# A change to a kernel

A Trainium2 kernel in raw Bass. Each change is traced through the code before it is run; then its result is given, and at the end why.

## The inputs

From the reference program:

~~~python
kernel_name = 'mk_sandwich_d1_jaxref_r8_a56e11'
_drawn_inputs = setup_inputs
def setup_inputs(seed: int=0):
    np.random.seed(seed)
    _w = jnp.asarray
    def _L0_attn_setup():
        import jax, jax.numpy as jnp
        import numpy as np
        DIM = 128
        BATCH = 4
        SEQ = 512
        key = jax.random.key(seed)
        ks = jax.random.split(key, 5)
        s = 1.0 / np.sqrt(DIM)
        x = jax.random.normal(ks[0], (BATCH, SEQ, DIM), dtype=jnp.float32)
        W_in = jax.random.uniform(ks[1], (DIM, DIM), jnp.float32, -s, s)
        b_in = jax.random.uniform(ks[2], (DIM,), jnp.float32, -s, s)
        W_out = jax.random.uniform(ks[3], (DIM, DIM), jnp.float32, -s, s)
        b_out = jax.random.uniform(ks[4], (DIM,), jnp.float32, -s, s)
        decay = jnp.float32(0.25)
        mix = jnp.float32(0.5)
        return {'x': x, 'W_in': W_in, 'b_in': b_in, 'W_out': W_out, 'b_out': b_out, 'decay': decay, 'mix': mix}
    _L0_attn_in = _L0_attn_setup()
    def _L0_ffn_setup():
        import jax, jax.numpy as jnp
        import numpy as np
        E = 8
        TOPK = 2
        D = 128
        F = 512
        B, S = (2, 64)
        def _gmm(x, W, expert_onehot):
            return jnp.einsum('te,td,edf->tf', expert_onehot, x, W)
        key = jax.random.key(seed)
        k1, k2, k3, k4, k5 = jax.random.split(key, 5)
        scale_d = 1.0 / np.sqrt(D)
        scale_f = 1.0 / np.sqrt(F)
        return {'inputs': jax.random.normal(k1, (B, S, D), jnp.float32), 'gate_kernel': jax.random.normal(k2, (D, E), jnp.float32) * scale_d, 'w0': jax.random.normal(k3, (E, D, F), jnp.float32) * scale_d, 'w1': jax.random.normal(k4, (E, D, F), jnp.float32) * scale_d, 'wo': jax.random.normal(k5, (E, F, D), jnp.float32) * scale_f}
    _L0_ffn_in = _L0_ffn_setup()
    _d = {'L0_attn_x': _L0_attn_in['x'], 'L0_attn_W_in': _L0_attn_in['W_in'], 'L0_attn_b_in': _L0_attn_in['b_in'], 'L0_attn_W_out': _L0_attn_in['W_out'], 'L0_attn_b_out': _L0_attn_in['b_out'], 'L0_attn_decay': _L0_attn_in['decay'], 'L0_attn_mix': _L0_attn_in['mix'], 'L0_ffn_gate_kernel': _L0_ffn_in['gate_kernel'], 'L0_ffn_w0': _L0_ffn_in['w0'], 'L0_ffn_w1': _L0_ffn_in['w1'], 'L0_ffn_wo': _L0_ffn_in['wo']}
    _x0 = _d['L0_attn_x']
    _d['L0_attn_x'] = jax.random.normal(jax.random.fold_in(jax.random.key(seed), 1), (8, 512, 128), dtype=_x0.dtype)
    del _x0
    return _d
def setup_inputs(seed=0):
    import zlib
    import numpy as np
    out = dict(_drawn_inputs(seed))
    spreads = {}
    factors = {}
    for name, (base, spread) in spreads.items():
        noise = np.random.default_rng([zlib.crc32(name.encode()), seed]).standard_normal(out[name].shape)
        drawn = base * np.exp(spread * noise) if base else spread * noise
        out[name] = jnp.asarray(drawn.astype(out[name].dtype))
    for name, factor in factors.items():
        out[name] = (out[name] * factor).astype(out[name].dtype)
    return out
~~~

## The kernel

This version passes the check below. Parts that the changes do not touch are left out, as marked.

~~~python
from contextlib import ExitStack
import concourse.bass as bass
from concourse import mybir
F32 = mybir.dt.float32
BF16 = mybir.dt.bfloat16
I32 = mybir.dt.int32
U32 = mybir.dt.uint32
ALU = mybir.AluOpType
ACT = mybir.ActivationFunctionType
AX = mybir.AxisListType
P = 128
B, S, D = 8, 512, 128
E, F, K = 8, 512, 2
T = B * S
G = S // P
FC = F // P
EPS = 1e-5
REGION = T + P
ROW = D + 3
TILES = T * K // P + E - 1
SPARE = TILES - T * K // P
# ... lines 22 to 24 left out
BIAS_ROWS = 96
# ... lines 26 to 36 left out
ROWS = 3
REST = 5
X_LOADS = 5
PAIRS = 4
# ... lines 41 to 46 stand in the diff
RANK_AT, TOTAL_AT, EARLY_AT = G * E, 2 * G * E, 2 * G * E + E
GROUPS = ((0, 2), (2, 4), (4, 6), (6, 7), (7, 8))
SD_GROUPS = ((0, 2), (2, 4), (4, 6), (6, 7), (7, 8))
def sandwich_kernel(nc, x_in, x_turned_in, w_in_turned_in, b_in_in, w_out_in, b_out_in, decay_in, mix_in,
                    gate_in, w0_in, w1_in, wo_in, out):
    ctx = ExitStack()
    with ctx:
        def sb(name, shape, dt=F32):
            return ctx.enter_context(nc.sbuf_tensor("sb_" + name, shape, dt))
        def sem(name):
            return ctx.enter_context(nc.semaphore(name))
        def pair(name, shape, dt=F32):
            return [sb(f"{name}{n}", shape, dt) for n in range(2)]
        expert_rows = nc.dram_tensor("expert_rows", [E * REGION + SPARE * P, ROW], F32)
# ... lines 61 to 64 left out
        w_out_wide = sb("w_out_wide", [P, WIDE])
        gate_w = sb("gate_w", [P, Z_WIDE])
        wide = sb("wide", [P, D + Z_WIDE])
        fold = wide[:, 0:WIDE]
        b_in = sb("b_in", [P, 1])
        b_col = sb("b_col", [P, 1])
        b_cols = sb("b_cols", [P, BIAS_ROWS])
        b_rows = sb("b_rows", [BIAS_ROWS, WIDE])
        b_part = [sb(f"b_part{n}", [BIAS_ROWS, WIDE], BF16) for n in range(3)]
        b_parts = sb("b_parts", [BIAS_ROWS, WIDE], BF16)
        b_rest, b_rest2 = (sb(n, [BIAS_ROWS, WIDE]) for n in ("b_rest", "b_rest2"))
        w_out = sb("w_out", [P, D])
        decay = sb("decay", [P, 1])
        mix = sb("mix", [P, 1])
# ... lines 79 to 84 left out
        ones_f = sb("ones_f", [P, P])
# ... lines 86 to 97 left out
        pad_row = sb("pad_row", [P, ROW])
# ... lines 99 to 174 left out
        bank = [ctx.enter_context(nc.psum_tensor(f"bank{n}", [P, 512], F32)) for n in range(8)]
        p_l1, p_l2 = bank[1:3]
        p_xeT = bank[0][:, 0:P]
        p_y = bank[4:6]
        p_gates, p_w_wide = bank[6][:, 0:Z_WIDE], bank[7][:, 0:WIDE]
# ... lines 180 to 186 stand in the diff
            half = p_halves(b)[j // (G // 2)]
            return half[:, j % (G // 2) * WIDE:(j % (G // 2) + 1) * WIDE]
        p_choice = bank[3]
        p_rank, p_total = p_choice[:, RANK_AT:TOTAL_AT], p_choice[:, TOTAL_AT:EARLY_AT]
# ... lines 191 to 197 stand in the diff
        s_gate_ps, s_gate_c, s_fold_ps, s_fold, s_split = (sem(n) for n in (
            "gate_ps", "gate_c", "fold_ps", "fold", "bias_split"))
        s_apart = sem("waited_apart")
        names_a = ("stats1 mv1 sd1 rs1 z_ps zs logits z_kept z_scaled turned_ps shifted mixed "
                   "hidden_ps hidden states attn_ps mean1 nm3 stats2 mv2 attn_square sd2 rs2 x1 "
                   "mean_square sd3 rs3 xn2 top8 gap choice onehot taken total tags "
                   "rank_ps place4 place count late2 late3 late_rs2 late_rs3")
        a = {n: sem("a_" + n) for n in names_a.split()}
        s_sent = [sem(f"rows_sent{n}") for n in range(ROWS)]
        rest = {n: sem("rest_" + n) for n in "stats mv sd rs mean".split()}
        s_early_sent = sem("early_rows_sent")
        s_spare, s_pads = sem("spare_rows"), sem("pads")
        s_b, s_table = sem("table_step"), sem("table")
        names_c = ("w0_now w1_now xeT_ps xeT l1_ps l2_ps silu gated y_ps y not_first y_pair "
                   "tanh signed y_weight")
        c = {n: sem("c_" + n) for n in names_c.split()}
        s_rows_in = [sem(f"tile_in{n}") for n in range(RING)]
        s_y_sent = [sem(f"y_sent{n}") for n in range(Y_SLOTS)]
        names_d = "out_end m stats mv sd rs nm normed normed_here normed_end out"
        d = {n: sem("d_" + n) for n in names_d.split()}
        s_pairs_in = [sem(f"pairs_in{n}") for n in range(len(GROUPS))]
        s_half_in = [sem(f"half_in{n}") for n in range(2)]
        s_out = sem("out_written")
# ... lines 221 to 234 left out
        def x_wide(b, j):
            return x[:, b * G + j, 0:WIDE]
        def z_tile(b, j):
            return x[:, b * G + j, WIDE:X_ROW]
# ... lines 239 to 242 left out
        def wait_logits(eng, b):
            eng.wait_ge(*((a["logits"], b + 1) if b < 2 else (a["z_kept"], b - 1)))
# ... lines 245 to 253 left out
        def batch_at(t, ahead):
            b, odd = divmod(t + ahead, STEP)
            return b + 1 if odd == 0 and FIRST_IN_SLOTS <= b + 1 < B else None
        block = ctx.enter_context(nc.Block())
        @block.sync
        def _(sp):
            tokens = x_in.rearrange("b (j p) d -> p (b j) d", p=P)
            def load_x(n, first, end):
                sp.dma_start(x[:, first * G:end * G, 0:D],
                             tokens[:, first * G:end * G]).then_inc(s_x[n], 16)
            def load_w(n, w):
                sp.dma_start(w_raw[:, n * WCOLS:(n + 1) * WCOLS].rearrange(
                    "p (e f) -> p e f", e=E), w.rearrange("e d f -> d e f")
                             ).then_inc(s_w_in[n], 16)
            def load_turned(n, first, end):
                sp.dma_start(x_turned[:, first * S:end * S],
                             x_turned_in[:, first * S:end * S]).then_inc(s_turned[n], 16)
            load_x(0, 0, 1)
            load_turned(0, 0, 1)
# ... lines 273 to 287 stand in the diff
                return sp.value_load(tile_row_i[0:1, t:t + 1], min_val=0,
                                     max_val=E * REGION + (SPARE - 1) * P)
            def load_tile(t, first):
                sp.dma_start(taken_rows[:, t % RING, :],
                             expert_rows[bass.ds(first, P), :]).then_inc(s_rows_in[t % RING], 16)
            for p in range(PHASES + 1):
                if p == PHASES:
                    sp.wait_ge(a["count"], B)
                    for e in range(E):
                        first = sp.value_load(pad_start_i[0:1, e:e + 1], min_val=e * REGION,
# ... lines 298 to 303 stand in the diff
                    sp.wait_ge(s_early_sent, EARLY_SENDS)
                for b in range(max(0, p - ROWS + 1), p + 1):
                    sp.wait_ge(s_sent[b % ROWS], sent_by(b))
                if p == PHASES:
                    sp.wait_ge(s_pads, 16 * E)
                    sp.wait_ge(s_spare, 16 * SPARE)
                for t in tiles_of_phase(p):
                    wait(sp, c["y_weight"], (t - RING) // PAIRS + 1)
                    wait(sp, c["xeT"], t - RING + 1)
                    load_tile(t, row_of_first if t == first_tile(p) else first_row(t))
            def wait_sent(tiles):
                for n in range(Y_SLOTS):
                    sp.wait_ge(s_y_sent[n], 16 * len(range(n, tiles, Y_SLOTS)))
            pairs = pair_rows[:].rearrange("(b p n) d -> p b (n d)", b=B, p=P)
            results = out.rearrange("b (j p) d -> p b j d", p=P)
            def load_pairs(g):
                first, end = GROUPS[g]
                sp.dma_start(pairs_of(first, end).rearrange("p (b n) -> p b n", b=end - first),
                             pairs[:, first:end]).then_inc(s_pairs_in[g], 16)
            def load_half(n):
                cols = pair_cols // 2
                first = pairs_in[B - 1][:, n * cols:(n + 1) * cols]
                sp.dma_start(first, pairs[:, B - 1, n * cols:(n + 1) * cols]
                             ).then_inc(s_half_in[n], 16)
            def write_out(g):
                first, end = GROUPS[g]
                sp.dma_start(results[:, first:end],
                             x[:, first * G:end * G, 0:D].rearrange("p (b j) d -> p b j d", j=G)
                             ).then_inc(s_out, 16)
            def write_half(n):
                sp.dma_start(results[:, B - 1, 2 * n:2 * n + 2],
# ... lines 335 to 341 left out
            sp.wait_ge(d["out"], 2)
# ... lines 343 to 346 left out
            sp.wait_ge(s_half_in[1], 16)
            sp.wait_ge(d["out"], 5)
            write_out(3)
            sp.wait_ge(d["out"], 6)
            write_out(1)
            sp.wait_ge(d["out"], 7)
            write_out(2)
            sp.wait_ge(d["out_end"], 1)
            write_half(1)
            sp.wait_ge(d["out_end"], 2)
            write_half(0)
            sp.wait_ge(s_out, 16 * (len(GROUPS) + 1))
        @block.gpsimd
        def _(pool):
# ... lines 361 to 363 left out
            pool.memset(ones_f[:], 1.0)
            pool.memset(ones_b[:], 1.0)
            pool.memset(pad_row[:], 0.0).then_inc(s_pool_step, 1)
            pool.wait_ge(s_pool_step, 1)
            pool.affine_select(out=ident, in_=ident, compare_op=ALU.not_equal, fill=1.0,
                               base=0, pattern=[[-1, P]], channel_multiplier=1)
            pool.affine_select(out=wide[:, 0:D], in_=wide[:, 0:D], compare_op=ALU.not_equal,
                               fill=1.0 - 1.0 / D, base=0, pattern=[[-1, P]],
                               channel_multiplier=1)
            pool.affine_select(out=before_b[:], in_=before_b[:], compare_op=ALU.is_gt, fill=0.0,
                               base=0, pattern=[[1, P]], channel_multiplier=-1)
            pool.memset(pad_row[:, D:D + 1], float(NO_PAIR))
            pool.iota(expert_i[:], pattern=[[1, E]], base=0, channel_multiplier=0)
            pool.iota(token2_i[:].rearrange("p (b j) -> p b j", b=B),
# ... lines 378 to 387 stand in the diff
                                   ALU.add).then_inc(a[f"late{k}"], 1)
                pool.wait_ge(a[f"late{k}"], late + 1)
                pool.tensor_tensor(rs[:], sd[:], minus_half[:].broadcast_to([P, G]),
                                   ALU.pow).then_inc(a[f"late_rs{k}"], 1)
            def rest_power():
                pool.wait_ge(rest["mv"], 1)
                pool.tensor_tensor(rest_sd[:], rest_mv[:, :, 1],
                                   eps[:].broadcast_to([P, (B - REST) * G]),
                                   ALU.add).then_inc(rest["sd"], 1)
                pool.wait_ge(rest["sd"], 1)
                pool.tensor_tensor(rest_rs[:], rest_sd[:],
                                   minus_half[:].broadcast_to([P, (B - REST) * G]),
                                   ALU.pow).then_inc(rest["rs"], 1)
            def split_bias():
                pool.wait_ge(s_const, 1)
                pool.wait_ge(s_fold, 1)
                pool.tensor_copy(b_part[0][:], b_rows[:]).then_inc(s_split, 1)
                pool.wait_ge(s_split, 1)
                pool.tensor_tensor(b_rest[:], b_rows[:], b_part[0][:],
                                   ALU.subtract).then_inc(s_split, 1)
                pool.wait_ge(s_split, 2)
                pool.tensor_copy(b_part[1][:], b_rest[:]).then_inc(s_split, 1)
                pool.wait_ge(s_split, 3)
                pool.tensor_tensor(b_rest2[:], b_rest[:], b_part[1][:],
                                   ALU.subtract).then_inc(s_split, 1)
                pool.wait_ge(s_split, 4)
                pool.tensor_copy(b_part[2][:], b_rest2[:]).then_inc(s_split, 1)
                pool.wait_ge(s_split, 5)
                for n in range(3):
                    last = pool.tensor_copy(b_parts[32 * n:32 * n + 1, :],
                                            b_part[n][32 * n:32 * n + 1, :])
                last.then_inc(s_split, 1)
            def send_row(b, n):
                if not is_batch(b):
                    return
                j, k = n // K, n % K
                if n == 0:
# ... lines 425 to 428 left out
                pool.indirect_dma_start(
                    expert_rows[:, :],
# ... lines 431 to 457 left out
            def one_over_sd(g, first, end):
                pool.wait_ge(d["mv"], end)
                pool.tensor_tensor(
                    sd4[:, first * G:end * G], mv4[:, first * G:end * G, 1],
                    eps[:].broadcast_to([P, (end - first) * G]), ALU.add).then_inc(d["sd"], 1)
                pool.wait_ge(d["sd"], g + 1)
                pool.tensor_tensor(
                    rs4[:, first * G:end * G], sd4[:, first * G:end * G],
                    minus_half[:].broadcast_to([P, (end - first) * G]),
# ... lines 467 to 482 left out
            one_over_sd(3, *SD_GROUPS[3])
# ... lines 484 to 494 stand in the diff
            def root1(b):
                act.wait_ge(a["mv1"], b + 1)
                act.activation(sd1[b][:], mv1[b][:, :, 1], ACT.Sqrt,
                               bias=eps[:]).then_inc(a["sd1"], 1)
# ... lines 499 to 508 stand in the diff
                    last = act.activation(rows_of_half(b, h)[:, :, D:X_ROW], z_of_half(b, h),
                                          ACT.Copy)
                last.then_inc(a["z_kept"], 1)
# ... lines 512 to 522 left out
            def root3(b):
                act.wait_ge(a["mean_square"], b + 1)
                act.activation(sd3[b % 2][:], mean_square[b % 2][:], ACT.Sqrt,
                               bias=eps[:]).then_inc(a["sd3"], 1)
            def mean_of_x(b):
                act.wait_ge(a["mv1"], b + 1)
                act.activation(mean1[b][:], mv1[b][:, :, 0], ACT.Copy,
                               scale=-D ** -0.5).then_inc(a["mean1"], 1)
            def rest_means():
                act.wait_ge(rest["mv"], 1)
                act.activation(rest_mean[:], rest_mv[:, :, 0], ACT.Copy,
                               scale=-D ** -0.5).then_inc(rest["mean"], 1)
            def squares(b, first, end):
                if b < REST:
                    means, at = mean1[b], 0
                else:
                    means, at = rest_mean, (b - REST) * G
                if first == 0:
                    act.wait_ge(a["x1"], b + 1)
                    act.wait_ge(*((a["mean1"], b + 1) if b < REST else (rest["mean"], 1)))
                    wait(act, a["mean_square"], b)
                    wait(act, a["late_rs3"], b - ROOT3 - 1)
                for j in range(first, end):
                    last = act.activation(square[:, j, :], x_tile(b, j), ACT.Square, scale=D ** -0.5,
                                          bias=means[:, at + j:at + j + 1],
                                          accum_out=mean_square[b % 2][:, j:j + 1])
                if end == G:
                    last.then_inc(a["mean_square"], 1)
            def scale_z(b, first, end):
# ... lines 552 to 555 left out
                if first == 0:
                    act.wait_ge(*((a["rs1"], b + 1) if b < REST else (rest["rs"], 1)))
                    act.wait_ge(a["z_kept"], b - 1)
                for j in range(first, end):
                    last = act.activation(z_tile(b, j), z_tile(b, j), ACT.Copy,
# ... lines 561 to 563 left out
            def shift(b):
                act.wait_ge(s_const, 2)
                act.wait_ge(a["turned_ps"], b - TURNED_FROM + 1)
                act.activation(shifted[b % 2][:, 1:S], p_turned[:, 0:S - 1], ACT.Copy,
                               scale=one_minus_mix[:]).then_inc(a["shifted"], 1)
            def relu(b):
                if b < TURNED_FROM:
                    act.wait_ge(a["hidden_ps"], b + 1)
                else:
                    act.wait_ge(a["mixed"], b - TURNED_FROM + 1)
                act.activation(hidden[b % 2], p_mixed[:] if b < TURNED_FROM else mixed[b % 2],
                               ACT.Relu, bias=b_in[:]).then_inc(a["hidden"], 1)
            def normalise3(b, first, end):
                n, to = b % 2, row[b % ROWS]
                if first == 0:
# ... lines 579 to 582 left out
                    act.activation(to[:, :, D], token2_f[:, b * G:(b + 1) * G], ACT.Copy)
                    act.wait_ge(a["nm3"], b + 1)
                for j in range(first, end):
                    act.activation(to[:, j, 0:D], x_tile(b, j), ACT.Identity,
                                   scale=rs3[n][:, j:j + 1],
                                   bias=nm3[n][:, j:j + 1]).then_inc(a["xn2"], 1)
            def a_slot(t, part):
# ... lines 590 to 593 left out
                if part == 0:
                    if to_shift[0] is not None:
                        shift(to_shift[0])
                    if to_relu[0] is not None and to_relu[0] > FIRST_IN_SLOTS:
# ... lines 598 to 602 left out
                    if squares_next is not None:
                        squares(squares_next, 2, 3)
# ... lines 605 to 624 left out
            def first_part(t):
                if is_tile(t):
                    act.wait_ge(c["xeT_ps"], t + 1)
                    act.activation(xeT[t % 2][:], p_xeT, ACT.Copy).then_inc(c["xeT"], 1)
            def gate_curve(t):
                if is_tile(t):
                    act.wait_ge(c["l1_ps"], t + 1)
                    act.activation(silu[t % 2][:], p_l1[:], ACT.Silu).then_inc(c["silu"], 1)
            chunks = {}
            def chunk_of(t):
                if not is_tile(t):
                    return
                if t == 0:
                    act.wait_ge(s_w_in[0], 16)
                for p in range(PHASES + 1):
                    if t == first_tile(p):
                        act.wait_ge(s_table, p + 1)
                chunks[t] = act.value_load(tile_chunk_i[0:1, t:t + 1], min_val=0,
                                           max_val=(E - 1) * FC)
            def fetch_w0(t):
                if not is_tile(t):
                    return
                act.activation(w0_now[t % 2][:].rearrange("p (c f) -> p c f", f=D),
                               w_raw_chunks[:, bass.ds(chunks[t], FC), :],
                               ACT.Copy).then_inc(c["w0_now"], 1)
            def take_y(t):
                if is_tile(t):
# ... lines 652 to 656 left out
                    act.activation(y_rows[t % Y_SLOTS][:], p_y[t % 2][:, 0:D], ACT.Copy,
# ... lines 658 to 681 left out
            def normalise_last():
                act.wait_ge(d["nm"], len(SD_GROUPS))
                for n in range((B - 1) * G, (B - 1) * G + G // 2):
# ... lines 685 to 696 stand in the diff
            root1(2)
            mean_of_x(0)
# ... lines 699 to 726 stand in the diff
            for k, s, t in slots():
                first_part(t)
# ... lines 729 to 735 left out
                chunk_of(t + 1)
# ... lines 737 to 755 left out
        def _(dve):
# ... lines 757 to 761 left out
            dve.memset(b_parts[:], 0.0)
# ... lines 763 to 767 left out
            def constants():
                dve.wait_ge(s_pool_const, 1)
                dve.tensor_scalar(region_b[:], expert_i[:], float(REGION), None, ALU.mult)
# ... lines 771 to 780 stand in the diff
                dve.tensor_scalar(band_part[:], ident_wide[:, 0:P + 1], one_minus_mix[:], None,
                                  ALU.mult).then_inc(s_band, 1)
                dve.wait_ge(s_band, 1)
# ... lines 784 to 789 stand in the diff
                                  ALU.mult)
            def mean_var(k, b, mv, of):
                wait_apart(dve, a[f"stats{k}"], b + 1 - (ROOT2 if k == 2 else 0))
                n = b % len(mv)
                for j in range(G):
                    last = dve.bn_aggr(mv[n][:, j, :], of[n][:, j, :])
# ... lines 796 to 809 left out
            def scale_half(b, h):
                rs = rs1[b][:, 2 * h:2 * h + 2, None].broadcast_to([P, 2, D])
                if b < 2:
                    dve.wait_ge(a["z_ps"], 2 * b + h + 1)
                    of = z_of_half(b, h)[:, :, E:]
                else:
                    dve.wait_ge(a["z_kept"], b - 1)
                    of = rows_of_half(b, h)[:, :, WIDE:]
                dve.tensor_tensor(rows_of_half(b, h)[:, :, WIDE:], of, rs,
                                  ALU.mult).then_inc(a["zs"], 1)
# ... lines 820 to 823 left out
            def keep_logits(b):
                for h in range(2):
                    last = dve.tensor_copy(rows_of_half(b, h)[:, :, D:WIDE],
# ... lines 827 to 854 left out
            def residual(b):
# ... lines 856 to 861 left out
                last.then_inc(a["x1"], 1)
            def offset3(b):
# ... lines 864 to 869 left out
                dve.scalar_tensor_tensor(out=nm3[b % 2][:], in0=means, scalar=-1.0,
                                         in1=rs3[b % 2][:], op0=ALU.mult,
                                         op1=ALU.mult).then_inc(a["nm3"], 1)
            def top(b):
                n = b % 2
                wait_apart(dve, a["x1"], b + 1)
# ... lines 876 to 903 left out
            def tags(b):
                n, to = b % 2, row[b % ROWS]
# ... lines 906 to 911 left out
                dve.tensor_tensor(to[:, :, D + 2], gap[n][:], rs3[n][:],
                                  ALU.mult).then_inc(a["tags"], 1)
            def put(b):
                n = b % 2
                dve.wait_ge(a["rank_ps"], b + 1)
                dve.tensor_tensor(
                    place4[n][:].rearrange("p k j e -> p k (j e)"),
                    onehot[n][:].rearrange("p k j e -> p k (j e)"),
                    p_rank[:, None, :].broadcast_to([P, K, G * E]),
                    ALU.mult).then_inc(a["place4"], 1)
                if b == 1:
                    dve.tensor_scalar(early_i[:], p_early,
                                      0.0, None, ALU.add)
                elif b == B - 3:
                    dve.tensor_scalar(count5_i[:], p_total,
                                      float(P - 1), None, ALU.add)
                elif b == B - 2:
                    dve.tensor_scalar(count6_i[:], p_total,
                                      float(P - 1), None, ALU.add)
                elif b == B - 1:
                    dve.tensor_tensor(pad_start_i[:], p_total,
                                      region_f[:], ALU.add)
                dve.tensor_scalar(count_i[n][:], p_total,
                                  float(P - 1 if b == B - 1 else 0), None,
                                  ALU.add).then_inc(a["count"], 1)
                dve.wait_ge(a["place4"], b + 1)
                with nc.allow_low_precision("whole numbers below 2 ** 24"):
                    dve.tensor_reduce(place[b % ROWS][:], place4[n][:], axis=AX.X,
                                      op=ALU.add).then_inc(a["place"], 1)
# ... lines 941 to 1018 left out
                done["last"] = signal(dve.tensor_copy(first_c[:, 0:E], used[:, 0:E]))
# ... lines 1020 to 1106 left out
                done["last"] = signal(dve.tensor_scalar(last_c[:, 2 * E:], tiles_i[:], float(P),
                                                        None, ALU.mult))
# ... lines 1109 to 1174 left out
            def times_gate_curve(t):
                if is_tile(t):
                    dve.wait_ge(c["silu"], t + 1)
                    dve.wait_ge(c["l2_ps"], t + 1)
                    dve.tensor_tensor(gated[t % 2][:], p_l2[:], silu[t % 2][:],
                                      ALU.mult).then_inc(c["gated"], 1)
            chunks = {}
            def chunk_of(t):
                if not is_tile(t):
                    return
                if t == 0:
                    dve.wait_ge(s_w_in[1], 16)
                for p in range(PHASES + 1):
                    if t == first_tile(p):
                        dve.wait_ge(s_table, p + 1)
                chunks[t] = dve.value_load(tile_chunk_i[0:1, t:t + 1], min_val=0,
                                           max_val=(E - 1) * FC)
            def fetch_w1(t):
                if not is_tile(t):
                    return
                dve.tensor_copy(w1_now[t % 2][:].rearrange("p (c f) -> p c f", f=D),
                                w_raw_chunks[:, bass.ds(chunks[t] + W_CHUNKS, FC), :]).then_inc(c["w1_now"], 1)
            def pairs_of_tiles(t):
# ... lines 1198 to 1213 left out
                dve.scalar_tensor_tensor(
                    out=signed[:, 0:n], in0=not_first[:, 0:n], scalar=-0.5,
                    in1=tanh_gap[group % 2][:, 0:n], op0=ALU.add,
                    op1=ALU.mult).then_inc(c["signed"], 1)
# ... lines 1218 to 1244 left out
            def offset(g):
                first, end = SD_GROUPS[g]
                dve.wait_ge(d["rs"], g + 1)
                dve.scalar_tensor_tensor(out=nm4[:, first * G:end * G],
                                         in0=mv4[:, first * G:end * G, 0], scalar=-1.0,
                                         in1=rs4[:, first * G:end * G], op0=ALU.mult,
                                         op1=ALU.mult).then_inc(d["nm"], 1)
            def normalise4(g, b, first, end):
                dve.wait_ge(d["nm"], g + 1)
                for n in range(b * G + first, b * G + end):
                    last = dve.tensor_scalar(sums(n), sums(n), rs4[:, n:n + 1], nm4[:, n:n + 1],
                                             ALU.mult, ALU.add)
# ... lines 1257 to 1283 left out
            def start1(b):
                sums1(b)
                mean_var(1, b, mv1, stats1)
            def start2(b):
                sums2(b)
# ... lines 1289 to 1299 stand in the diff
            start1(2)
            residual(0)
            top(0)
            choice(0)
            choose(0)
            offset3(0)
# ... lines 1306 to 1313 stand in the diff
            choose(1)
            offset3(1)
            put(1)
            tags(1)
            scan(2)
            scale_z(3)
# ... lines 1320 to 1338 stand in the diff
                elif t == 2:
                    use_tiles(1)
# ... lines 1341 to 1348 left out
                chunk_of(t + 1)
                times_gate_curve(t - 1)
                fetch_w1(t + 1)
# ... lines 1352 to 1417 left out
        def _(pe):
            pe.wait_ge(s_pool_step, 1)
            def fold_gates():
                pe.wait_ge(s_gate_w, 16 * 2)
# ... lines 1422 to 1428 stand in the diff
                          stop=True).then_inc(s_fold_ps, 1)
            def times_folded(b):
                if b == 0:
# ... lines 1432 to 1439 stand in the diff
                        at = (b * G + 2 * h + j) * P
                        last = pe.matmul(p_z(b)[h][:, j * Z_WIDE:(j + 1) * Z_WIDE],
                                         x_turned[:, at:at + P], wide[:, D:], start=True,
                                         stop=True)
                    last.then_inc(a["z_ps"], 1)
            def mix_and_turn(b):
                if b == 0:
                    pe.wait_ge(s_band, 2)
                else:
                    pe.wait_ge(a["hidden"], b)
                pe.matmul(p_mixed[:], zero_b[:], ones_b[0:1, None, :].broadcast_to([1, G, P]),
                          start=True, stop=False)
                for j in range(G):
                    if j % 2 == 0:
                        pe.wait_ge(a["zs"], 2 * b + j // 2 + 1)
                    n = P + 1 if j < G - 1 else P
                    last = pe.matmul(p_mixed[:, j * P:j * P + n], z_tile(b, j), band[:, 0:n],
                                     start=False, stop=(j == G - 1))
                last.then_inc(a["hidden_ps"], 1)
            def turn(b):
                pe.wait_ge(a["z_scaled"], b - TURNED_FROM + 1)
                pe.wait_ge(a["x1"], b)
                for j in range(G):
                    last = pe.transpose(p_turned[:, j * P:(j + 1) * P], z_tile(b, j), ident)
                last.then_inc(a["turned_ps"], 1)
# ... lines 1465 to 1478 stand in the diff
                pe.wait_ge(a["states"], b + 1)
                for j in range(G):
                    last = pe.matmul(p_attn(b, j), states[b % 2][:, j * P:(j + 1) * P],
                                     w_out_wide[:], start=False, stop=(j % (G // 2) == 1))
                last.then_inc(a["attn_ps"], 1)
            def ranks(b):
                n = b % 2
                pe.wait_ge(a["total"], b + 1)
                if b == 0:
                    pe.wait_ge(a["logits"], 2)
                else:
                    pe.wait_ge(a["count"], b)
                pe.matmul(p_total, ones_b[:], taken[1 - n][:, G, :], start=True, stop=True)
                if b == 1:
                    for j in (0, 1, G):
                        pe.matmul(p_early, ones_b[:], taken[n][:, j, :], start=(j == 0),
                                  stop=(j == G))
                pe.matmul(p_rank, before_b[:],
                          taken[n][:, 0:G, :].rearrange("p j e -> p (j e)"), start=True,
                          stop=False)
                for j in range(G - 1):
                    pe.matmul(p_rank[:, (j + 1) * E:G * E], ones_b[:],
                              taken[n][:, j:j + 1, :].broadcast_to([P, G - 1 - j, E]),
                              start=False, stop=False)
                pe.matmul(p_rank, ones_b[0:1, :],
                          region_b[0:1, None, :].broadcast_to([1, G, E]), start=False,
                          stop=False)
                pe.matmul(p_rank, ones_b[:],
                          taken[n][:, G:G + 1, :].broadcast_to([P, G, E]), start=False,
                          stop=True).then_inc(a["rank_ps"], 1)
# ... lines 1509 to 1529 left out
            def chunk_of(t):
                if is_tile(t):
                    for p in range(PHASES + 1):
                        if t == first_tile(p):
                            pe.wait_ge(s_table, p + 1)
                    chunks[t] = pe.value_load(tile_chunk_i[0:1, t:t + 1], min_val=0,
                                              max_val=(E - 1) * FC)
            def two_layers(t):
# ... lines 1538 to 1542 left out
                layer(p_l1, xeT[n][:], w0_now[n]).then_inc(c["l1_ps"], 1)
# ... lines 1544 to 1546 left out
            def last_layer(t):
                if not is_tile(t):
                    return
                if t == 0:
                    pe.wait_ge(s_w_in[2], 16)
                    pe.wait_ge(a["x1"], 3)
# ... lines 1553 to 1561 left out
                last.then_inc(c["y_ps"], 1)
            def fill(bank, n):
# ... lines 1564 to 1601 stand in the diff
                a_slot(t, 1)
_INS = ["L0_attn_x", "x_turned", "w_in_turned", "L0_attn_b_in", "L0_attn_W_out", "L0_attn_b_out",
# ... lines 1604 to 1624 left out
~~~

## The check

Each version is built for the chip and then run in the instruction-level simulator with its race detector on. The run must end, and the outputs must be finite and agree with the reference within bounds. A version can fail by a data race, a semaphore race, a deadlock, NaN or inf, wrong values, a read of memory that it has not written, or a refusal by the build. The simulator fills memory that was never written with NaN and refuses most reads of bytes that still belong to an earlier tile.

## Change 1, to the kernel above

~~~diff
--- before.py
+++ after.py
@@ -41,6 +41,7 @@
 ROOT2, ROOT3 = 3, 3
 FIRST_IN_SLOTS = 3
 TURNED_FROM = 4
+SPARE_PHASE = 3
 WIDE = D + E
 Z_WIDE = E + D
 X_ROW = D + E + D
@@ -180,7 +181,8 @@
         p_b_wide = bank[7][0:BIAS_ROWS, WIDE:2 * WIDE]
         p_turned, p_mixed = bank[6], bank[5]
         def p_z(b):
-            return (bank[2], bank[3]) if b == 1 else (bank[0], bank[1])
+            return {1: (bank[2], bank[3]), 5: (bank[2], bank[4]), 7: (bank[2], bank[4])}.get(
+                b, (bank[0], bank[1]))
         def p_halves(b):
             return (bank[2], bank[4]) if b == 1 else (bank[6], bank[7])
         def p_attn(b, j):
@@ -191,7 +193,7 @@
         p_early = p_choice[:, EARLY_AT:EARLY_AT + E]
         s_x = [sem(f"x_in{n}") for n in range(X_LOADS)]
         s_turned = [sem(f"x_turned_in{n}") for n in range(X_LOADS)]
-        s_gate_w, s_small = sem("gate_and_w_in"), sem("small_in")
+        s_gate_w, s_mix, s_small = sem("gate_and_w_in"), sem("mix_in"), sem("small_in")
         s_band, s_b_cols = sem("band"), sem("b_cols")
         s_w_in = [sem("w0_in"), sem("w1_in"), sem("wo_in")]
         s_pool_const, s_pool_step, s_const = sem("pool_const"), sem("pool_step"), sem("const")
@@ -273,15 +275,15 @@
             sp.dma_start(gate_w[:, 0:E], gate_in).then_inc(s_gate_w, 16)
             load_x(1, 1, 2)
             load_turned(1, 1, 2)
-            sp.wait_ge(s_small, 16 * 5)
+            sp.wait_ge(s_gate_w, 16 * 2)
             load_x(2, 2, 3)
             load_turned(2, 2, 3)
             load_x(3, 3, 4)
             load_turned(3, 3, 4)
-            load_x(4, 4, B)
             load_turned(4, 4, B)
             load_w(0, w0_in)
             load_w(1, w1_in)
+            load_x(4, 4, B)
             sp.dma_start(w_raw[:, 2 * WCOLS:].rearrange("p (e c n) -> p e c n", e=E, c=FC),
                          wo_in.rearrange("e (c p) n -> p e c n", p=P)).then_inc(s_w_in[2], 16)
             def first_row(t):
@@ -298,6 +300,12 @@
                                               max_val=e * REGION + T)
                         sp.dma_start(expert_rows[bass.ds(first, P), :],
                                      pad_row[:]).then_inc(s_pads, 16)
+                if p == SPARE_PHASE:
+                    sp.wait_ge(s_pool_const, 1)
+                    for n in range(SPARE):
+                        first = E * REGION + n * P
+                        sp.dma_start(expert_rows[first:first + P, :],
+                                     pad_row[:]).then_inc(s_spare, 16)
                 sp.wait_ge(s_table, p + 1)
                 row_of_first = first_row(first_tile(p))
                 if p == 0:
@@ -378,10 +386,6 @@
                       pattern=[[K * S, B], [K, G]], base=0, channel_multiplier=K * G)
             pool.iota(tile_i[:], pattern=[[P, LAST_TILES]], base=0,
                       channel_multiplier=0).then_inc(s_pool_const, 1)
-            pool.wait_ge(s_pool_const, 1)
-            for n in range(SPARE):
-                first = E * REGION + n * P
-                pool.dma_start(expert_rows[first:first + P, :], pad_row[:]).then_inc(s_spare, 16)
             def late_power(k, late, b, ready, variance, sd, rs):
                 pool.wait_ge(*ready)
                 pool.tensor_tensor(sd[:], variance, eps[:].broadcast_to([P, G]),
@@ -484,11 +488,11 @@
         @block.scalar
         def _(act):
             act.dma_start(gate_w[:, E:], w_in_turned_in).then_inc(s_gate_w, 16)
+            for to, of, s in ((mix, mix_in, s_mix), (decay, decay_in, s_small)):
+                act.dma_start(to[:], of.rearrange("(o n) -> o n", o=1).broadcast_to(
+                    [P, 1])).then_inc(s, 16)
+            act.dma_start(b_col[:], b_out_in.rearrange("(p o) -> p o", o=1)).then_inc(s_small, 16)
             act.dma_start(w_out[:], w_out_in).then_inc(s_small, 16)
-            for to, of in ((mix, mix_in), (decay, decay_in)):
-                act.dma_start(to[:], of.rearrange("(o n) -> o n", o=1).broadcast_to(
-                    [P, 1])).then_inc(s_small, 16)
-            act.dma_start(b_col[:], b_out_in.rearrange("(p o) -> p o", o=1)).then_inc(s_small, 16)
             act.dma_start(b_in[:], b_in_in.rearrange("(p o) -> p o", o=1)).then_inc(s_small, 16)
             act.wait_ge(s_const, 1)
             act.activation(unused[:], eps[:], ACT.Sqrt)
@@ -499,10 +503,6 @@
             def folded_gates():
                 act.wait_ge(s_gate_ps, 1)
                 act.activation(wide[:, D:], p_gates, ACT.Copy).then_inc(s_gate_c, 1)
-            def folded_weights():
-                act.wait_ge(s_fold_ps, 1)
-                act.activation(w_out_wide[:], p_w_wide, ACT.Copy)
-                act.activation(b_rows[:], p_b_wide, ACT.Copy).then_inc(s_fold, 1)
             def keep_z(b):
                 act.wait_ge(a["z_ps"], 2 * b + 2)
                 for h in range(2):
@@ -685,12 +685,10 @@
                     last = act.activation(sums(n), sums(n), ACT.Identity,
                                           scale=rs4[:, n:n + 1], bias=nm4[:, n:n + 1])
                 last.then_inc(d["normed_end"], 1)
+            root1(0)
             folded_gates()
-            root1(0)
-            folded_weights()
             relu(0)
             root1(1)
-            keep_z(2)
             squares2(0)
             root2(0)
             relu(1)
@@ -699,28 +697,29 @@
             squares(0, 0, G)
             root3(0)
             normalise3(0, 0, G)
-            keep_z(3)
+            keep_z(2)
             mean_of_x(1)
             squares2(1)
             root2(1)
+            keep_z(3)
             relu(2)
             root1(3)
             squares(1, 0, G)
             root3(1)
             normalise3(1, 0, G)
             keep_z(4)
+            keep_z(5)
             mean_of_x(2)
             squares2(2)
             root2(2)
-            keep_z(5)
+            keep_z(6)
             relu(3)
-            keep_z(6)
+            squares(2, 0, G)
+            root3(2)
+            keep_z(7)
             root1(4)
             mean_of_x(3)
             mean_of_x(4)
-            keep_z(7)
-            squares(2, 0, G)
-            root3(2)
             act.activation(unused[:], eps[:], ACT.Silu)
             chunk_of(0)
             fetch_w0(0)
@@ -771,10 +770,8 @@
                 dve.tensor_scalar(region_f[:], expert_i[:], float(REGION), None, ALU.mult)
                 dve.tensor_copy(token2_f[:], token2_i[:])
                 dve.tensor_copy(tile_f[:], tile_i[:])
-            def small_weights():
-                dve.wait_ge(s_small, 16 * 5)
-                dve.tensor_scalar(b_cols[:], ones_f[:, 0:BIAS_ROWS], b_col[:], None,
-                                  ALU.mult).then_inc(s_b_cols, 1)
+            def bands():
+                dve.wait_ge(s_mix, 16)
                 dve.tensor_scalar(one_minus_mix[:], mix[:], -1.0, 1.0, ALU.mult,
                                   ALU.add).then_inc(s_const, 1)
                 dve.wait_ge(s_const, 2)
@@ -784,6 +781,14 @@
                 dve.scalar_tensor_tensor(out=band[:], in0=ident_wide[:, 1:P + 2], scalar=mix[:],
                                          in1=band_part[:], op0=ALU.mult,
                                          op1=ALU.add).then_inc(s_band, 1)
+            def bias_columns():
+                dve.wait_ge(s_small, 16 * 4)
+                dve.tensor_scalar(b_cols[:], ones_f[:, 0:BIAS_ROWS], b_col[:], None,
+                                  ALU.mult).then_inc(s_b_cols, 1)
+            def folded_weights():
+                dve.wait_ge(s_fold_ps, 1)
+                dve.tensor_copy(w_out_wide[:], p_w_wide)
+                dve.tensor_copy(b_rows[:], p_b_wide).then_inc(s_fold, 1)
             def decays():
                 dve.tensor_scalar(decay_row[:].rearrange("p (j n) -> p j n", j=G),
                                   ones_f[:, None, :].broadcast_to([P, G, P]), decay[:], None,
@@ -1289,11 +1294,13 @@
                 mean_var(2, b, mv2, stats2)
             constants()
             start1(0)
-            small_weights()
+            bands()
             scale_z(0)
             keep_logits(0)
+            bias_columns()
             decays()
             start1(1)
+            folded_weights()
             scan(0)
             scale_z(1)
             keep_logits(1)
@@ -1306,8 +1313,8 @@
             put(0)
             tags(0)
             scan(1)
+            start1(3)
             scale_z(2)
-            start1(3)
             residual(1)
             top(1)
             choice(1)
@@ -1320,19 +1327,19 @@
             table_start(0)
             table_end(0)
             use_tiles(0)
-            start1(4)
             residual(2)
-            chunk_of(0)
-            fetch_w1(0)
             top(2)
             choice(2)
             choose(2)
             offset3(2)
+            put(2)
             tags(2)
+            start1(4)
             inverse(1, 4, REST, sd1, rs1)
+            chunk_of(0)
+            fetch_w1(0)
             for k, s, t in slots():
                 if t == 0:
-                    put(FIRST_IN_SLOTS - 1)
                     table_start(1)
                 elif t == 1:
                     table_end(1)
@@ -1422,7 +1429,7 @@
                 pe.matmul(p_gates, wide[:, 0:D], gate_w[:], start=True,
                           stop=True).then_inc(s_gate_ps, 1)
             def fold_weights():
-                pe.wait_ge(s_small, 16 * 5)
+                pe.wait_ge(s_small, 16 * 4)
                 pe.matmul(p_w_wide, w_out[:], fold, start=True, stop=True)
                 pe.wait_ge(s_b_cols, 1)
                 pe.matmul(p_b_wide, b_cols[:], fold, start=True,
@@ -1432,8 +1439,12 @@
                     pe.wait_ge(s_gate_c, 1)
                 elif b == 2:
                     pe.wait_ge(a["logits"], 1)
-                elif b > 2:
+                elif b == 5:
+                    pe.wait_ge(a["x1"], 2)
+                elif b in (3, 4):
                     pe.wait_ge(a["z_kept"], b - 2)
+                elif b > 5:
+                    pe.wait_ge(a["z_kept"], b - 3)
                 pe.wait_ge(s_turned[min(b, X_LOADS - 1)], 16)
                 for h in range(2):
                     for j in (0, 1):
@@ -1465,14 +1476,19 @@
             def times_w_out(b):
                 if b == 0:
                     pe.wait_ge(s_fold, 1)
+                elif b == 1:
                     pe.wait_ge(s_split, 6)
-                elif b == 1:
                     pe.wait_ge(a["logits"], 2)
                 elif b < TURNED_FROM:
                     pe.wait_ge(a["x1"], 1 if b == 2 else b)
                 else:
                     pe.wait_ge(a["mixed"], b - TURNED_FROM + 1)
                 for half in p_halves(b):
+                    if b == 0:
+                        pe.matmul(half[:, 0:2 * WIDE], ones_f[0:1, :],
+                                  b_rows[0:1, None, :].broadcast_to([1, G // 2, WIDE]),
+                                  start=True, stop=False)
+                        continue
                     pe.matmul(half[:, 0:2 * WIDE], ones_b[0:BIAS_ROWS, :],
                               b_parts[:, None, :].broadcast_to([BIAS_ROWS, G // 2, WIDE]),
                               start=True, stop=False)
@@ -1564,38 +1580,38 @@
                 for _ in range(n):
                     pe.matmul(bank[:], ones_b[:], ones_b[:, None, :].broadcast_to([P, FC, P]),
                               start=True, stop=True)
-            fill(bank[4], 8)
+            fill(bank[4], 9)
             pe.wait_ge(s_pool_const, 1)
             fold_gates()
+            fill(bank[4], 1)
             times_folded(0)
+            mix_and_turn(0)
             fold_weights()
             times_folded(1)
-            mix_and_turn(0)
-            times_folded(2)
             times_w_out(0)
             mix_and_turn(1)
-            times_folded(3)
+            times_folded(2)
             ranks(0)
             times_w_out(1)
+            times_folded(3)
             mix_and_turn(2)
             times_folded(4)
             ranks(1)
+            times_folded(5)
             times_w_out(2)
-            times_folded(5)
+            times_folded(6)
             mix_and_turn(3)
-            times_folded(6)
             times_folded(7)
+            ranks(2)
+            pe.wait_ge(a["z_kept"], B - 2)
+            fill(p_l1, 10)
             for k, s, t in slots():
                 if is_tile(t - 1):
                     pe.wait_ge(c["xeT"], t)
-                if t == 0:
-                    pe.wait_ge(a["z_kept"], B - 2)
                 turn_tile(t)
                 if t == 0:
                     fill(p_l1, 2)
                 two_layers(t - 1)
-                if t == 0:
-                    ranks(FIRST_IN_SLOTS - 1)
                 a_slot(t, 0)
                 chunk_of(t)
                 last_layer(t - 2)
~~~

### Trace

1. The hunks, in order.
 - Constants: `SPARE_PHASE = 3`.
 - `p_z`: batches 5 and 7 move to bank 2 and bank 4.
 - Semaphores: new `s_mix`, taken out of `s_small`.
 - SP: the wait on `s_small` becomes `s_gate_w` 32; `load_x(4, 4, B)` moves behind w0 and w1; the spare-row DMAs arrive, guarded by `s_pool_const`.
 - Pool: the spare-row DMAs leave with their wait.
 - ACT: order is now mix, decay, b_col, w_out, b_in; `folded_weights` leaves; `root1(0)`, `keep_z`, `squares(2)` and `root3(2)` move.
 - DVE: `small_weights` splits into `bands` and `bias_columns`; `folded_weights` arrives; `start1(3)`, `start1(4)`, `put(2)`, `chunk_of(0)` and `fetch_w1(0)` move.
 - PE: the `s_small` wait is 64; `times_folded` waits change; `times_w_out(0)` seeds from fp32 `b_rows`; the program is reordered, with more fills and an earlier `ranks(2)`.

2. `p_z`. Batch 5 writes banks 2 and 4, last used by `p_halves(1)`. Its wait is `a["x1"]` 2, which `residual(1)` raises after reading those halves. Batch 7 waits for `z_kept` 4, which is `keep_z(5)`, the reader of the same banks. Batch 6 waits for 3, which is `keep_z(4)`, reader of banks 0 and 1. Batches 3 and 4 wait for 1 and 2, meaning `keep_z(2)` and `keep_z(3)`. Every bank is released before reuse.

3. Bank 4 later. `p_y` is banks 4 and 5. Before the slots PE waits for `z_kept` B-2 = 6, which is `keep_z(7)`, so tile 0's y cannot overwrite batch 7's z. `fill(p_l1, 10)` writes bank 1 after the same wait, and `keep_z(6)` has read it by then. Closed.

4. Semaphore totals. `s_small` now gets decay, b_col, w_out and b_in: 4 * 16 = 64. Both printed waits, in `bias_columns` and `fold_weights`, ask for 64, the full total, so no partial set can meet them. `s_mix` gets 16 and `bands` waits for 16. The counts agree.

5. Who needs each small input?
 - `mix`: read in `bands`, after `s_mix` 16.
 - `decay`: read in `decays()`, which follows `bias_columns()` on DVE, after 64.
 - `b_col`: read in `bias_columns`, after 64.
 - `w_out`: read in `fold_weights`, after 64.
 - `b_in`: read by ACT in `relu`, `ACT.Relu, bias=b_in[:]`. The only printed wait there for b = 0 is `act.wait_ge(a["hidden_ps"], b + 1)`. Does `hidden_ps` 1 imply the `b_in` DMA has landed?

6. Before the change it did. `small_weights` waited for all five loads (80) and then raised `s_band`. `mix_and_turn(0)` waits for `s_band` 2 and raises `hidden_ps`. That chain carried the arrival of `b_in` to ACT.

7. After the change, the chain is followed backwards. `hidden_ps` 1 comes from `mix_and_turn(0)`, which waits for `s_band` 2 and `zs` 1 and 2.
 - `s_band`: raised in `bands()`, whose first wait is `dve.wait_ge(s_mix, 16)`; `s_const` follows from DVE itself.
 - `zs`: raised by `scale_z(0)`. DVE's order is `constants(); start1(0); bands(); scale_z(0); keep_logits(0); bias_columns()`. The 64 wait comes after `scale_z(0)`.
 - PE in front: `fold_gates` (`s_gate_w` 32), fill, `times_folded(0)` (`s_gate_c` 1, `s_turned[0]`), `mix_and_turn(0)`. `fold_weights`, with the 64 wait, comes next, after `mix_and_turn(0)`.
 - ACT in front of `relu(0)`: `s_const` 1, `root1(0)` on `mv1`, `folded_gates` on `s_gate_ps`.
 - SP brings no `s_small` wait into it: its former wait for 80 is now `s_gate_w` 32.
 No printed wait for `s_small` precedes `relu(0)` on any path.

8. Could ACT's own queue order it? ACT issues the `b_in` DMA earlier in its own program. The Trainium skill's DMA page says the only order an author has is the full completion count, and that completion is not FIFO per issuing engine. So issuing it first does not help, nor does the arrival of mix on the same queue. A few parts of DVE's prologue and of `sums1` and `scale_z` are left out. A hidden `s_small` wait for the old 80 could never be met with four increments, and none is seen in the waits that the diff rewrote. The DMA's write of `b_in` and ACT's read at `relu(0)` are unordered.

9. Does the read come early enough for NaN? The b_in load is the last of six small loads on ACT. `relu(0)` comes after the x load, statistics, the band build and five PE matmuls of `mix_and_turn(0)`. In time the bytes probably have landed, so a finite value is likely while the order is still missing. The fault is the race rather than stale bytes.

10. `folded_weights` on DVE. `p_w_wide` and `p_b_wide` are in bank 7, written before `s_fold_ps`. DVE may read PSUM, and the copies raise `s_fold` at the second. `times_w_out(0)` waits for `s_fold` 1 before it writes banks 6 and 7. `p_gates` in bank 6 was read before `s_gate_c`, which PE waited for in `times_folded(0)`. The new seed matmul reads `ones_f` (Pool, before `s_pool_const`, which PE awaits) and `b_rows` (behind `s_fold`), both fp32. `b_parts` is first used in batch 1, behind `s_split` 6. Closed.

11. Possible deadlocks. DVE `folded_weights` needs PE `fold_weights`, which needs `b_cols` from DVE's earlier `bias_columns` and PE's `mix_and_turn(0)`, which needs `zs` 2 from the earlier `scale_z(0)`. No cycle. `keep_z(2)` now follows `normalise3(0)`, which needs `offset3(0)` and `attn_ps` 1; PE issues `times_w_out(0)` before `times_folded(2)`. `scale_z(2)` on DVE comes after `offset3(0)`, so it can meet `z_kept` 1. `squares(2)` before `keep_z(7)` needs `x1` 3, hence `times_w_out(2)`, which precedes `times_folded(6)`. `put(2)` needs `ranks(2)`, issued before the final `z_kept` wait. All clear.

12. Spare rows. SP writes them from `pad_row` after `s_pool_const` and increments `s_spare`; the wait at `p == PHASES` still asks for 16 * SPARE. The value of PHASES is left out, so whether phase 3 is reached is not shown by a printed line; no fault is charged.

13. Weighing. The bank moves and the cross-engine order hold. The missing edge is certain by construction: the DMA of `b_in` against ACT's read in `relu(0)`, whose chain now runs through `s_mix` and no longer through `s_small`. It is met early, and a race detector that follows semaphores should report it. The forecast is a data race on `b_in`.

Verdict before the run: it fails with a data race (chance of passing: 6 in 100).

### Result

The version failed with a data race.

~~~text
RaceCondition: Single-core race (core 0)
READ(sb_b_in) without proper synchronization with prior op WRITE(sb_b_in) that updates small_in to 64, but this READ only waited on small_in >= 0. The prior op is SDMA packets on HWDGE queue of Activation (qActDynamicHW) engines 0,1,2,3,4,5,6,7,8,9,10,11,12,13,14,15 (#5 on engine 0).
Prior Instruction I-2000 : ACT DMACopy out=[dt.float32@sb_b_in_set:[[1, 128], [1, 1]]] in=[dt.float32@in_L0_attn_b_in_set:[[1, 128], [1, 1]]] queue=qActDynamicHW mode=Copy oob_is_err=True cce_op=AluOpType.bypass single_packet=False ant_dge_precooked=True  update:S[small_in]+=16
Current Instruction I-2008 : ACT Activation wait:S[a_hidden_ps]>=1 out=[dt.float32@sb_early_set+1024:[[4096, 128], [1, 512]]] in=[dt.float32@bank5_set:[[512, 128], [1, 512]], dt.float32@sb_b_in_set:[[1, 128], [1, 1]], 1, 0] func=ActivationFunctionType.Relu  update:S[a_hidden]++1
~~~

## Trying a fix

Step 7 found it: I-2000 is the `b_in` load that brings `small_in` to 64, I-2008 is `relu(0)`, whose wait for `a_hidden_ps` 1 carries `small_in` only at 0. A wait for 64 on ACT, in front of that first read, covers the later calls too.

~~~diff
--- before.py
+++ after.py
@@ -568,4 +568,6 @@
                                scale=one_minus_mix[:]).then_inc(a["shifted"], 1)
             def relu(b):
+                if b == 0:
+                    act.wait_ge(s_small, 16 * 4)
                 if b < TURNED_FROM:
                     act.wait_ge(a["hidden_ps"], b + 1)
~~~

The four loads on `s_small` total 64, so the new wait can pass only when `b_in` has landed. All four are issued earlier on ACT and need nothing from another engine, so no deadlock arises. `decay`, `b_col` and `w_out` already have readers behind 64, and `mix` is behind `s_mix` 16. What remains is a second fault that the early race hid, likely among the moved banks, slot waits or spare rows, some of whose lines are left out. Chance of passing: 77 in 100.

The patched version failed with a data race.

~~~text
RaceCondition: Serialization hazard (Pool instruction with Q7 core 0 reading SBUF partitions 32-47 then Pool instruction with Q7 core 2 reading SBUF partitions 32-47): the earlier instruction is Pool instruction #25 and engine Pool is only synchronized with Pool instructions through #23 when the current instruction issues; two Q7 cores both reading, or both writing, the same 16 SBUF partitions at the same time can corrupt data and hang the Pool engine (seen on trn2 hardware). Make the Pool engine wait for the earlier instruction's completion before it issues the current one.
Earlier instruction:
I-1389 :  PL TensorCopy out=[dt.bfloat16@sb_b_parts_set+4352:[[136, 1], [1, 136]]] in=[dt.bfloat16@sb_b_part1_set+4352:[[136, 1], [1, 136]]] 
Current instruction:
[cut]
~~~

### A second try, on top of the first

The first fault is gone: `b_in` is no longer named, and another fault shows. I-1389, Pool #25, is the copy with n = 1 in `split_bias`. It starts at partition 32, so core 0 serves 32-47. The current instruction, cut from the message, has core 2 there, so it likely starts at partition 0. Pool is synchronized through #23, the copy behind `s_split` 5; the last increment, on n = 2, is never awaited by Pool in the printed lines. Before the change `times_w_out(0)` waited for `s_split` 6, and `attn_ps` likely carried that back to Pool; the change moved the wait to batch 1. Pool itself has to wait for 6. The end of `split_bias` covers whatever follows and leaves PE's new order alone. No other printed Pool compute operand starts past partition 0.

~~~diff
--- before.py
+++ after.py
@@ -422,4 +422,5 @@
                                             b_part[n][32 * n:32 * n + 1, :])
                 last.then_inc(s_split, 1)
+                pool.wait_ge(s_split, 6)
             def send_row(b, n):
                 if not is_batch(b):
~~~

`s_split` gets five single increments and then the one on n = 2, so 6 is the full total and follows #24 and #25 as well. All six come from Pool, ahead of the wait, so it adds no dependence on another engine and no deadlock. The three copies among themselves use core 0 on different partitions. A third fault may still hide in the slots or the spare rows, where lines are left out. Chance of passing: 80 in 100.

The patched version passed the check.

The pass confirms that both waits together satisfy the check; the second was not run without the first, nor the patched version on a chip. The patch cures both faults. Waiting on `s_small` also holds `relu(0)` for `decay`, `b_col` and `w_out`. "No other printed Pool compute operand starts past partition 0" is false: n = 2 starts at 64, inside the new wait's cover. The path through `attn_ps` and the current instruction's start partition were guessed.

## Why change 1 failed

The Trainium skill's DMA page decides the first fault: only the full completion count means that the data landed, and completion is not FIFO per issuing engine. `small_weights` waited for 16 * 5 before it raised `s_band`, so the relu inherited the arrival of `b_in`. A chip has the same hazard; whether stale bytes would be read was not run.

The runs showed a second fault. A Pool instruction's cores are counted from its operand's start partition, and the skill's GPSIMD page says that consecutive Pool instructions are not a barrier between cores. Two cores can thus be on the same 16 partitions at once, and that hazard is real on trn2. PE's `pe.wait_ge(s_split, 6)` in batch 0 likely protected Pool's next work, through batch 0's results.

The trace in hindsight. Step 7 decided the first fault; step 6 named the lost protection and step 8 ruled out queue order. Recounted: `s_small` gets 4 * 16 = 64, `s_mix` 16, and both waits printed in the change ask for 64.

Step 9 guessed at timing; the message confirms the missing order and says nothing of stale bytes. Step 7 kept to printed waits, and step 8 named the left-out parts of DVE's prologue; the message settles that no wait which carries `s_small` to `relu(0)` hides there. Step 12 left PHASES open; the patched version passes with those spare-row lines unchanged.

Step 10 closed `b_parts` by its reader on PE alone. It did not ask who else had leaned on the wait for `s_split` 6 in batch 0, and Pool had no wait of its own for that count. Step 13's statement that the cross-engine order holds is false: `b_in` lost its order through DVE and PE, and Pool was left without a wait on its own copies. The second fault was not foreseen. In the printed `split_bias` only the last of the three copies into `b_parts` raises the sixth count. Each copy covers one partition, served by core 0, so the three follow one another on that core.

To carry over. When a shared wait is split or moved later, list every reader of every load it covered and every engine that inherited order through it, including the engine that raised the count. For each that still needs the order, find a remaining chain to the full count, or to the completion of its own earlier instructions.
